# A change to a kernel

A Trainium2 kernel in raw Bass. Each change is traced through the code before it is run; then its result is given, and at the end why.

## The inputs

From the reference program:

~~~python
kernel_name = 'mk_seq_postln_d1_jaxref_r8_d81b5e'
_drawn_inputs = setup_inputs
def setup_inputs(seed: int=0):
    np.random.seed(seed)
    _w = jnp.asarray
    def _L0_attn_setup():
        import jax, jax.numpy as jnp
        import numpy as np
        D_MODEL = 128
        D_STATE = 128
        BATCH = 8
        SEQ = 512
        key = jax.random.key(seed)
        ks = jax.random.split(key, 10)
        s = 0.1
        return {'x': jax.random.normal(ks[0], (BATCH, SEQ, D_MODEL), dtype=jnp.float32), 'Wi': jax.random.normal(ks[1], (D_STATE, D_MODEL), dtype=jnp.float32) * 0.02, 'bi': jnp.zeros((D_STATE,), dtype=jnp.float32), 'Ws': jax.random.normal(ks[2], (D_STATE, D_MODEL), dtype=jnp.float32) * 0.02, 'bs': jnp.zeros((D_STATE,), dtype=jnp.float32), 'Wo': jax.random.normal(ks[3], (D_MODEL, D_STATE), dtype=jnp.float32) * 0.02, 'bo': jnp.zeros((D_MODEL,), dtype=jnp.float32), 'A': jax.random.normal(ks[4], (D_STATE, D_STATE), dtype=jnp.float32) * s, 'B': jax.random.normal(ks[5], (D_STATE, D_STATE), dtype=jnp.float32) * s, 'C': jax.random.normal(ks[6], (D_STATE, D_STATE), dtype=jnp.float32) * s}
    _L0_attn_in = _L0_attn_setup()
    def _L0_ffn_setup():
        import jax, jax.numpy as jnp
        import numpy as np
        DIM = 128
        HIDDEN = 384
        SCALE = 1.0 / 127.0
        def _dequant(w_int, dtype):
            return w_int.astype(dtype) * jnp.asarray(SCALE, dtype)
        key = jax.random.key(seed)
        k_x, k_g, k_u, k_d = jax.random.split(key, 4)
        x = jax.random.normal(k_x, (4, 256, DIM), dtype=jnp.float32)
        w_gate = jax.random.randint(k_g, (HIDDEN, DIM), -127, 128, dtype=jnp.int32)
        w_up = jax.random.randint(k_u, (HIDDEN, DIM), -127, 128, dtype=jnp.int32)
        w_down = jax.random.randint(k_d, (DIM, HIDDEN), -127, 128, dtype=jnp.int32)
        return {'x': x, 'w_gate': w_gate, 'w_up': w_up, 'w_down': w_down}
    _L0_ffn_in = _L0_ffn_setup()
    _d = {'L0_attn_x': _L0_attn_in['x'], 'L0_attn_Wi': _L0_attn_in['Wi'], 'L0_attn_bi': _L0_attn_in['bi'], 'L0_attn_Ws': _L0_attn_in['Ws'], 'L0_attn_bs': _L0_attn_in['bs'], 'L0_attn_Wo': _L0_attn_in['Wo'], 'L0_attn_bo': _L0_attn_in['bo'], 'L0_attn_A': _L0_attn_in['A'], 'L0_attn_B': _L0_attn_in['B'], 'L0_attn_C': _L0_attn_in['C'], 'L0_ffn_w_gate': _L0_ffn_in['w_gate'], 'L0_ffn_w_up': _L0_ffn_in['w_up'], 'L0_ffn_w_down': _L0_ffn_in['w_down']}
    _x0 = _d['L0_attn_x']
    _d['L0_attn_x'] = jax.random.normal(jax.random.fold_in(jax.random.key(seed), 1), (8, 512, 128), dtype=_x0.dtype)
    del _x0
    return _d
def setup_inputs(seed=0):
    import zlib
    import numpy as np
    out = dict(_drawn_inputs(seed))
    spreads = {'L0_attn_bi': (0.0, 0.1), 'L0_attn_bs': (0.0, 0.1), 'L0_attn_bo': (0.0, 0.1)}
    factors = {}
    for name, (base, spread) in spreads.items():
        noise = np.random.default_rng([zlib.crc32(name.encode()), seed]).standard_normal(out[name].shape)
        drawn = base * np.exp(spread * noise) if base else spread * noise
        out[name] = jnp.asarray(drawn.astype(out[name].dtype))
    for name, factor in factors.items():
        out[name] = (out[name] * factor).astype(out[name].dtype)
    return out
~~~

## The kernel

This version passes the check below. Parts that the changes do not touch are left out, as marked.

~~~python
import concourse.bass as bass
from concourse import mybir
from contextlib import ExitStack
BATCH, SEQ, D, HIDDEN = 8, 512, 128, 384
STEPS = 16
BLK = STEPS * BATCH
NBLK = SEQ // STEPS
HT = HIDDEN // D
EPS = 1e-5
SCALE = 1.0 / 127.0
RSQRT_MAGIC = 0x5F3759DF - 0x40000000 - 0x00400000
NEWTON = 3
X_EARLY = 8
X_CHUNKS = [(0, BLK), (BLK, 2 * BLK), (2 * BLK, 4 * BLK), (4 * BLK, X_EARLY * BLK),
            (X_EARLY * BLK, SEQ * BATCH)]
EARLY = 72
LATE = BLK - EARLY
TAIL_WARM = 4
EPS_COLUMN = (D * EPS) ** 0.5
WARM = 512
COLS = 32
HEAD = 40
def post_ln_recurrent_block(nc, x_t, w_chain, w_out, bo_row, w_gate_up, w_down, out):
    fp32, int32 = mybir.dt.float32, mybir.dt.int32
    ALU = mybir.AluOpType
    TANH = mybir.ActivationFunctionType.Tanh
    SQUARE = mybir.ActivationFunctionType.Square
    COPY = mybir.ActivationFunctionType.Copy
    ctx = ExitStack()
    with ctx:
        def sb(name, shape, dt=fp32):
            return ctx.enter_context(nc.sbuf_tensor(name, shape, dt))
        def bank(name):
            return ctx.enter_context(nc.psum_tensor(name, [128, 512], fp32))
        def sem(name):
            return ctx.enter_context(nc.semaphore(name))
# ... lines 37 to 41 left out
        C, Wo_T = wo[:, 0:D], wo[:, D:2 * D]
        bo_sb = sb("bo_sb", [1, D])
# ... lines 44 to 49 left out
        WoC_T = sb("WoC_T", [D, D])
        mix_x_T = sb("mix_x_T", [D, D])
# ... lines 52 to 54 left out
        out_bias = sb("out_bias", [D, D + 1])
        warm = nc.const_aps.tensor(1.0, [128, 512], mybir.dt.bfloat16)
        ones = sb("ones", [128, BLK])
        row0 = sb("row0", [128, BLK])
        ident = sb("ident", [128, 128])
        x_blk = sb("x_blk", [D, 2, BATCH + BLK])
        h = sb("h", [D, 2, BLK])
        x1 = sb("x1", [BLK, 2, D])
        x1_T = sb("x1_T", [D, BLK])
# ... lines 64 to 73 left out
        square_sum = sb("square_sum", [BLK, 3, 1])
        squares = sb("squares", [BLK, 3, D + 1])
        root = sb("root", [BLK, 6])
        mean_stats = sb("mean_stats", [D, 2, 6])
        mean_of = sb("mean_of", [D, 2, 2])
        wd_mean = sb("wd_mean", [D, HT])
        sum_T = sb("sum_T", [D, BLK])
        raw = sb("raw", [D, 2 * HT, LATE])
        scaled = sb("scaled", [D, 2 * HT, LATE])
        th_late = sb("th_late", [D, HT, LATE])
        gate_up = sb("gate_up", [D, HT, LATE])
        gt_early = sb("gt_early", [D, HT, EARLY])
        hid_last = sb("hid_last", [D, HT, BLK])
        pre = [bank("pre_even"), bank("pre_odd")]
        mix_bank = [bank("mix_even"), bank("mix_odd")]
        gate_ps, up_ps, down_ps = (bank(n) for n in ("gate_ps", "up_ps", "down_ps"))
        warm_ps = bank("warm_ps")
        def mix(parity):
            return mix_bank[parity][:, 0:D]
        def x1T(parity):
            return mix_bank[parity][:, D:D + BLK]
# ... lines 95 to 101 left out
        last_sum_T = pre[0][:, 0:BLK]
        late_sum = mix_bank[0][0:LATE, 0:D + 1]
        early_roots = mix_bank[1][:, D:D + EARLY]
        late_roots = mix_bank[1][:, 2 * D:2 * D + LATE]
        late_raw = pre[1][:, 0:2 * HT * LATE]
        last_down = warm_ps
        bwi_loaded, aws_loaded, wo_loaded, ffn_loaded = sem("bwi_loaded"), sem("aws_loaded"), sem("wo_loaded"), sem("ffn_loaded")
        x_loaded = [sem(f"x_loaded{i}") for i in range(len(X_CHUNKS))]
        consts_ready = sem("consts_ready")
        products = sem("products")
        folded = sem("folded")
        centred = sem("centred")
        weights_ready = sem("weights_ready")
# ... lines 115 to 118 left out
        mix_ready = sem("mix_ready")
        x1_ready = sem("x1_ready")
        x1T_ready, x1T_copied = sem("x1T_ready"), sem("x1T_copied")
        gate_ready, up_ready = sem("gate_ready"), sem("up_ready")
        th_ready = sem("th_ready")
        hid_ready = sem("hid_ready")
        down_ready = sem("down_ready")
        y_ready = sem("y_ready")
        y_stored = [sem("y_stored_even"), sem("y_stored_odd")]
        dve_step = sem("dve_step")
        var_ready, root_ready = sem("var_ready"), sem("root_ready")
        squares_ready = sem("squares_ready")
        sum_T_ready, sum_T_copied = sem("sum_T_ready"), sem("sum_T_copied")
        roots_spread = sem("roots_spread")
        raw_ready, raw_copied, scaled_ready = sem("raw_ready"), sem("raw_copied"), sem("scaled_ready")
        LAST = NBLK - 1
        block = ctx.enter_context(nc.Block())
        @block.sync
        def _(sp):
# ... lines 138 to 143 left out
            sp.dma_start(wo[:], w_out[:, :]).then_inc(wo_loaded, 16)
            sp.dma_start(bo_sb[:], bo_row[:, :]).then_inc(wo_loaded, 16)
            sp.wait_ge(h_ready, 4)
            sp.dma_start(wgu_int[:], w_gate_up[:, :]).then_inc(ffn_loaded, 16)
# ... lines 148 to 154 left out
            def store(k, parity):
                sp.wait_ge(y_ready, k + 2)
                sp.dma_start(out[bass.ds(k * BLK, BLK), :], y[:, parity, :]).then_inc(y_stored[parity], 16)
            store(0, 0)
# ... lines 159 to 171 left out
        def _(pool):
            nc.gpsimd.memset(ones[:], 1.0).then_inc(consts_ready, 1)
            pool.wait_ge(consts_ready, 1)
            nc.gpsimd.affine_select(out=ident[:], in_=ones[:], compare_op=ALU.is_equal, fill=0.0,
                                    base=0, pattern=[[-1, 128]],
                                    channel_multiplier=1).then_inc(consts_ready, 1)
            nc.gpsimd.affine_select(out=row0[:], in_=ones[:], compare_op=ALU.is_equal, fill=0.0,
                                    base=0, pattern=[[0, BLK]],
                                    channel_multiplier=1).then_inc(consts_ready, 1)
            nc.gpsimd.memset(out_bias[:], 0.0).then_inc(consts_ready, 1)
            pool.wait_ge(consts_ready, 4)
            nc.gpsimd.memset(minus_half[:], -0.5).then_inc(consts_ready, 1)
            nc.gpsimd.memset(stats_eps[:, :, 6:8], 0.0).then_inc(consts_ready, 1)
            nc.gpsimd.memset(stats_eps[:, :, 8:9], D * EPS).then_inc(consts_ready, 1)
            nc.gpsimd.memset(root[:], 0.0).then_inc(consts_ready, 1)
            nc.gpsimd.memset(out_bias[0:1, D:D + 1], EPS_COLUMN).then_inc(consts_ready, 1)
            pool.wait_ge(consts_ready, 9)
            def copy_x(k, parity, first=False):
                if not first:
                    pool.wait_ge(x_blk_used, k - 1)
                if first and parity == 0:
                    nc.gpsimd.tensor_copy(x_blk[:, parity, BATCH:BATCH + BLK],
                                          x_sb[:, 0:BLK]).then_inc(x_blk_ready, 1)
                else:
                    nc.gpsimd.tensor_copy(x_blk[:, parity, :],
                                          x_sb[:, bass.ds(k * BLK - BATCH, BATCH + BLK)]
                                          ).then_inc(x_blk_ready, 1)
            pool.wait_ge(x_loaded[0], 16)
            copy_x(0, 0, first=True)
            pool.wait_ge(x_loaded[1], 16)
            copy_x(1, 1, first=True)
            pool.wait_ge(x_loaded[2], 16)
            copy_x(2, 0)
            copy_x(3, 1)
            pool.wait_ge(x_loaded[3], 16)
            with nc.gpsimd.Fori(2, X_EARLY // 2) as j:
                copy_x(j * 2, 0)
# ... lines 209 to 223 left out
        def _(act):
# ... lines 225 to 237 left out
            def period(k, parity, ffn=True):
                for i in range(STEPS):
                    chain_tanh(k, i, parity)
                    if ffn and 10 <= i < 10 + HT:
                        gate_tanh(k - 1, i - 10)
# ... lines 243 to 248 left out
            for i in range(STEPS):
                chain_tanh(LAST, i, 1)
                if 9 <= i < 9 + HT:
                    gate_tanh(LAST - 1, i - 9)
            def square_sums(n, rows, v):
                nc.scalar.activation(squares[0:rows, n, :], v, SQUARE, scale=D ** -0.5,
                                     accum_out=square_sum[0:rows, n, :]).then_inc(squares_ready, 1)
            act.wait_ge(gate_ready, LAST + 1)
            nc.scalar.activation(th[:, :, 0:EARLY], gate_ps[:, 0:HT * BLK].rearrange(
                "p (j n) -> p j n", j=HT)[:, :, 0:EARLY], TANH, scale=0.5).then_inc(th_ready, 1)
            act.wait_ge(mix_ready, LAST + 2)
            square_sums(0, LATE, late_sum)
            act.wait_ge(raw_ready, 1)
            nc.scalar.activation(raw[:], late_raw.rearrange("p (j n) -> p j n", j=2 * HT),
                                 COPY).then_inc(raw_copied, 1)
            act.wait_ge(down_ready, LAST)
            square_sums(1, BLK, down_ps[:, 0:D + 1])
            act.wait_ge(scaled_ready, 1)
            nc.scalar.activation(th_late[:], scaled[:, 0:HT, :], TANH, scale=0.5).then_inc(th_ready, 1)
            act.wait_ge(down_ready, LAST + 1)
            square_sums(2, BLK, last_down[:, 0:D + 1])
        @block.tensor
        def _(pe):
            def mm(out, lhsT, rhs, start, stop):
                for c in range(0, D, COLS):
                    last = nc.tensor.matmul(out[c:c + COLS, :], lhsT[:, c:c + COLS], rhs,
                                            start=start, stop=stop, skip_group_check=True)
                return last
            def chain_step(k, i, parity):
                at = i * BATCH
                rhs = h[:, parity, at - BATCH:at] if i else h[:, 1 - parity, BLK - BATCH:BLK]
                pe.wait_ge(h_ready, k * STEPS + i)
                mm(z(k, i, parity), A_T, rhs, start=False,
                   stop=True).then_inc(z_ready, 1)
            def pre_x(k, parity):
                pe.wait_ge(x_blk_ready, k + 1)
                mm(pre[parity][:, 0:BLK], BWi_T, x_blk[:, parity, BATCH:BATCH + BLK],
                   start=True, stop=False)
            def pre_prev_x(parity):
                mm(pre[parity][:, 0:BLK], AWs_T, x_blk[:, parity, 0:BLK], start=False, stop=False)
            def pre_bias(parity):
                mm(pre[parity][:, 0:BLK], ident[:], z_wide[:], start=False, stop=True)
            def keep_warm(columns):
                mm(warm_ps[:, 0:columns], warm[:, 0:128], warm[:, 0:columns], start=True, stop=True)
            def mm_rows(out, lhsT, rhs, rows, start, stop):
                for c in range(0, rows, COLS):
                    d = min(c + COLS, rows)
                    last = nc.tensor.matmul(out[c:d, :], lhsT[:, c:d], rhs,
                                            start=start, stop=stop, skip_group_check=True)
                return last
            def mix_bias(parity):
                mm(mix(parity), row0[:], out_bias[:, 0:D], start=True, stop=False)
# ... lines 301 to 303 left out
            def mix_h(parity):
                mm(mix(parity), h[:, parity, :], WoC_T[:], start=False,
                   stop=True).then_inc(mix_ready, 1)
            def turn_x1(k, parity):
                pe.wait_ge(x1_ready, k + 1)
                mm(x1T(parity), x1[:, parity, :], ident[:], start=True,
                   stop=True).then_inc(x1T_ready, 1)
            def gate(k, j):
                pe.wait_ge(x1T_copied, k + 1)
                last = mm(gate_ps[:, j * BLK:(j + 1) * BLK], wgu[:, j * D:(j + 1) * D], x1_T[:],
                          start=True, stop=True)
                if j == HT - 1:
                    last.then_inc(gate_ready, 1)
            def up(j):
                last = mm(up_ps[:, j * BLK:(j + 1) * BLK], wgu[:, HIDDEN + j * D:HIDDEN + (j + 1) * D],
                          x1_T[:], start=True, stop=True)
                if j == HT - 1:
                    last.then_inc(up_ready, 1)
            def residual(k):
                pe.wait_ge(y_ready, k + 1)
                mm(down_ps[:, 0:D], x1_T[:], ident[:], start=True, stop=False)
            def down(k, j):
                pe.wait_ge(hid_ready, k + 1)
                if isinstance(k, int) and k == 0:
                    pe.wait_ge(weights_ready, 2)
                last = mm(down_ps[:, 0:D], hid[:, j, :], wd[:, j * D:(j + 1) * D],
                          start=False, stop=(j == HT - 1))
                if j == HT - 1:
                    last.then_inc(down_ready, 1)
            def period(k, parity, down_job=True):
                for i in range(STEPS):
                    chain_step(k, i, parity)
                    if not down_job and 1 <= i < 5:
                        keep_warm(WARM)
                    if i == 0:
                        mix_h(1 - parity)
                    if i == 1 and down_job:
                        residual(k - 2)
                    if 2 <= i < 2 + HT and down_job:
                        down(k - 2, i - 2)
                    if i == 5:
                        pre_x(k + 1, 1 - parity)
                    if i == 6:
                        turn_x1(k - 1, 1 - parity)
                    if i == 7:
                        pre_prev_x(1 - parity)
                    if i == 8:
                        if not down_job:
                            pe.wait_ge(weights_ready, 1)
                        gate(k - 1, 0)
                        gate(k - 1, 1)
                    if i == 9:
                        gate(k - 1, 2)
                    if 10 <= i < 10 + HT:
                        up(i - 10)
                    if i == 13:
                        pre_bias(1 - parity)
                    if i == 14:
                        mix_bias(parity)
                    if i == 15:
                        mix_x(parity)
# ... lines 365 to 379 left out
            for i in range(1, STEPS):
# ... lines 381 to 399 left out
                if i == 9:
                    pe.wait_ge(centred, 1)
                    mm(gate_ps[:, 0:D], C, Wo_T, start=True, stop=True).then_inc(products, 1)
                if i == 11:
                    pe.wait_ge(folded, 4)
                    mm(up_ps[:, 0:D], Ws, WoC_T[:], start=True, stop=True).then_inc(products, 1)
                if i == 12:
                    nc.tensor.matmul(down_ps[0:1, 0:D], bs_col, WoC_T[:], start=True, stop=True,
                                     skip_group_check=True).then_inc(products, 1)
                if i == 14:
                    pe.wait_ge(folded, 6)
                    mix_bias(0)
                if i == 15:
# ... lines 413 to 416 left out
                period(j * 2 + 1, 1)
                period(j * 2 + 2, 0)
            x_last = x_blk[:, 1, BATCH:BATCH + BLK]
            early_h, late_h = h[:, 1, 0:EARLY], h[:, 1, EARLY:BLK]
            def early(out, weights, j):
                return mm(out[:, j * BLK:j * BLK + EARLY], weights, x1_T[:, 0:EARLY], start=True, stop=True)
            def late(n, weights):
                return mm(late_raw[:, n * LATE:(n + 1) * LATE], weights, sum_T[:, EARLY:BLK],
                          start=True, stop=True)
            def spread_roots(out, n, rows):
                return mm(out, root[:, n:n + 1].to_broadcast([BLK, D]), ident[:, 0:rows], start=True, stop=True)
            def eps_column(out):
                return mm(out[:, D:D + 1], row0[:], out_bias[:, D:D + 1], start=True, stop=True)
            gate_w = [wgu[:, j * D:(j + 1) * D] for j in range(HT)]
            up_w = [wgu[:, HIDDEN + j * D:HIDDEN + (j + 1) * D] for j in range(HT)]
            for i in range(STEPS):
# ... lines 433 to 451 left out
                if i == 9:
                    mm_rows(mix(1), early_h, WoC_T[:], EARLY, start=False, stop=True).then_inc(mix_ready, 1)
                    mm(last_sum_T[:, 0:EARLY], WoC_T[:], early_h, start=False,
                       stop=True).then_inc(sum_T_ready, 1)
                if i == 10:
                    up(0)
                    up(1)
                if i == 11:
                    up(2)
                    mm_rows(late_sum, row0[:], out_bias[:], LATE, start=True, stop=False)
                if i == 12:
                    mm_rows(late_sum[:, 0:D], x_last[:, EARLY:BLK], mix_x_T[:], LATE, start=False, stop=False)
                    pe.wait_ge(y_ready, LAST)
                    eps_column(down_ps)
                    residual(LAST - 1)
                if i == 13:
                    pe.wait_ge(root_ready, 3)
                    spread_roots(early_roots, 2, EARLY).then_inc(roots_spread, 1)
                if i == 14:
                    keep_warm(WARM)
                if i == 15:
                    pe.wait_ge(x1T_copied, LAST + 1)
                    for j in range(HT):
                        last = early(gate_ps, gate_w[j], j)
                    last.then_inc(gate_ready, 1)
            pe.wait_ge(h_ready, SEQ)
            mm_rows(late_sum[:, 0:D], late_h, WoC_T[:], LATE, start=False, stop=True).then_inc(mix_ready, 1)
            mm(last_sum_T[:, EARLY:BLK], WoC_T[:], late_h, start=False, stop=True).then_inc(sum_T_ready, 1)
            pe.wait_ge(hid_ready, LAST)
            for j in range(HT):
                last = early(up_ps, up_w[j], j)
            last.then_inc(up_ready, 1)
            pe.wait_ge(sum_T_copied, 1)
            for n, weights in enumerate(gate_w + up_w):
                last = late(n, weights)
            last.then_inc(raw_ready, 1)
            for j in range(HT):
                down(LAST - 1, j)
            pe.wait_ge(root_ready, 4)
            spread_roots(late_roots, 3, LATE).then_inc(roots_spread, 1)
            for _ in range(TAIL_WARM):
                keep_warm(384)
            eps_column(last_down)
            pe.wait_ge(x1T_copied, LAST + 2)
            mm(last_down[:, 0:D], x1_T[:], ident[:], start=True, stop=False)
            for j in range(HT):
                pe.wait_ge(hid_ready, LAST + 2 + j)
                last = mm(last_down[:, 0:D], hid_last[:, j, :], wd[:, j * D:(j + 1) * D],
                          start=False, stop=(j == HT - 1))
            last.then_inc(down_ready, 1)
        @block.vector
        def _(dve):
            class Counter:
                at = 0
            def signal(ins):
                Counter.at = Counter.at + 1
                ins.then_inc(dve_step, 1)
                return Counter.at
            def scratch(n):
                return mv[:, n, 0:1], mv[:, n, 1:2], rs[:, n, 0:1], rs[:, n, 1:2], rs[:, n, 3:4]
            def root_pair(n):
                return rs[:, n, 1:3]
            def ln_stats(v, n):
                return signal(nc.vector.bn_stats(stats[:, n, :], v))
            def ln_moments(n, before):
                dve.wait_ge(dve_step, before)
                if not isinstance(before, int):
                    nc.vector.nop(nofuse=True)
                return signal(nc.vector.bn_aggr(mv[:, n, :], stats[:, n, :]))
# ... lines 521 to 560 left out
            LN_OPS = 5 + 2 * NEWTON
            def norm1(k, parity):
                dve.wait_ge(mix_ready, k + 1)
                v = mix(parity)
                ln_out(x1[:, parity, :], v, 0, ln_root(0, ln_stats(v, 0)), x1_ready)
            def copy_x1T(k, parity):
                dve.wait_ge(x1T_ready, k + 1)
                nc.vector.tensor_copy(x1_T[:], x1T(parity)).then_inc(x1T_copied, 1)
            def tiles(ps):
                return ps[:, 0:HT * BLK].rearrange("p (j n) -> p j n", j=HT)
            def gated_tiles(k):
                dve.wait_ge(th_ready, HT * (k + 1))
                return signal(nc.vector.scalar_tensor_tensor(
                    out=gt[:], in0=th[:], scalar=1.0, in1=tiles(gate_ps), op0=ALU.add, op1=ALU.mult))
            def hidden_tiles(k, gated):
                dve.wait_ge(dve_step, gated)
                dve.wait_ge(up_ready, k + 1)
                nc.vector.tensor_tensor(hid[:], gt[:], tiles(up_ps), ALU.mult).then_inc(hid_ready, 1)
            def hidden(k):
                hidden_tiles(k, gated_tiles(k))
            def norm2(k, parity, stored=None, down_ps=down_ps):
                dve.wait_ge(down_ready, k + 1)
                v = down_ps[:, 0:D]
# ... lines 584 to 587 left out
            dve.wait_ge(products, 1)
            nc.vector.tensor_copy(BWi_T, gate_ps[:, 0:D]).then_inc(folded, 1)
            dve.wait_ge(products, 2)
            nc.vector.tensor_copy(AWs_T, up_ps[:, 0:D]).then_inc(folded, 1)
            dve.wait_ge(products, 3)
            z_copied = signal(nc.vector.tensor_copy(z_col[:], down_ps[:, 0:1]))
            dve.wait_ge(consts_ready, 9)
            dve.wait_ge(dve_step, z_copied)
            nc.vector.tensor_scalar(z_wide[:], ones[:], z_col[:], None, ALU.mult).then_inc(folded, 1)
            dve.sem_inc(y_ready, 1)
            def without_mean(v, n):
                rows = v.shape[0]
                at = signal(nc.vector.bn_stats(mean_stats[0:rows, n, :], v))
                dve.wait_ge(dve_step, at)
                at = signal(nc.vector.bn_aggr(mean_of[0:rows, n, :], mean_stats[0:rows, n, :]))
                dve.wait_ge(dve_step, at)
                return nc.vector.tensor_scalar(v, v, mean_of[0:rows, n, 0:1], None, ALU.subtract)
            dve.wait_ge(wo_loaded, 32)
            without_mean(Wo_T, 0).then_inc(centred, 1)
            bo_centred = signal(without_mean(bo_sb[:], 1))
            dve.wait_ge(products, 4)
            nc.vector.tensor_copy(WoC_T[:], gate_ps[:, 0:D]).then_inc(folded, 1)
            dve.wait_ge(products, 5)
            nc.vector.scalar_tensor_tensor(out=mix_x_T[:], in0=ident[:], scalar=-1.0 / D,
                                           in1=up_ps[:, 0:D], op0=ALU.add, op1=ALU.add).then_inc(folded, 1)
            dve.wait_ge(products, 6)
            dve.wait_ge(dve_step, bo_centred)
            nc.vector.tensor_tensor(out_bias[0:1, 0:D], bo_sb[:], down_ps[0:1, 0:D],
                                    ALU.add).then_inc(folded, 1)
            dve.wait_ge(ffn_loaded, 32)
            nc.vector.tensor_scalar(wgu[:], wgu_int[:], SCALE, None, ALU.mult).then_inc(weights_ready, 1)
            wd_scaled = signal(nc.vector.tensor_scalar(wd[:], wd_int[:], SCALE, 0.5, ALU.mult, ALU.mult))
            wd_tiles = wd[:].rearrange("p (j n) -> p j n", j=HT)
            norm1(0, 0)
            copy_x1T(0, 0)
            dve.wait_ge(dve_step, wd_scaled)
            at = signal(nc.vector.tensor_reduce(wd_mean[:], wd_tiles, mybir.AxisListType.X, ALU.add))
            dve.wait_ge(dve_step, at)
            at = signal(nc.vector.tensor_scalar(wd_mean[:], wd_mean[:], -1.0 / D, None, ALU.mult))
            dve.wait_ge(dve_step, at)
            nc.vector.tensor_tensor(wd_tiles, wd_tiles, wd_mean[:].to_broadcast([D, HT, D]),
                                    ALU.add).then_inc(weights_ready, 1)
            hidden(0)
            norm1(1, 1)
            copy_x1T(1, 1)
# ... lines 633 to 640 left out
            def period(k, parity, stored):
                norm1(k - 1, 1 - parity)
                copy_x1T(k - 1, 1 - parity)
                norm2(k - 2, parity, stored)
                hidden(k - 1)
# ... lines 646 to 650 left out
            period(LAST - 1, 0, NBLK // 2 - 2)
            def last_stats(n, rows, v):
                at = signal(nc.vector.bn_stats(stats_eps[0:rows, n, 0:6], v))
                dve.wait_ge(dve_step, at)
                nc.vector.bn_aggr(mean_var[0:rows, n, :], stats_eps[0:rows, n, :]).then_inc(var_ready, 1)
            def times_root(dst, v, n):
                dve.wait_ge(root_ready, n + 1)
                return nc.vector.tensor_tensor(dst, v, root[:, n:n + 1].to_broadcast([BLK, D]), ALU.mult)
            def by_tiles(roots, tiles, columns):
                return roots.rearrange("p (j n) -> p j n", j=1).to_broadcast([D, tiles, columns])
            dve.wait_ge(mix_ready, LAST)
            last_stats(0, BLK, mix(0))
            times_root(x1[:, 0, :], mix(0), 0).then_inc(x1_ready, 1)
            dve.wait_ge(down_ready, LAST - 1)
            last_stats(1, BLK, down_ps[:, 0:D])
            copy_x1T(LAST - 1, 0)
            dve.wait_ge(y_stored[1], 16 * (NBLK // 2 - 2))
            times_root(y[:, 1, :], down_ps[:, 0:D], 1).then_inc(y_ready, 1)
            dve.wait_ge(mix_ready, LAST + 1)
            last_stats(2, EARLY, mix(1)[0:EARLY, :])
            dve.wait_ge(sum_T_ready, 1)
            early_sum = signal(nc.vector.tensor_copy(sum_T[:, 0:EARLY], last_sum_T[:, 0:EARLY]))
            gated = gated_tiles(LAST - 1)
            dve.wait_ge(dve_step, early_sum)
            dve.wait_ge(roots_spread, 1)
            nc.vector.tensor_tensor(x1_T[:, 0:EARLY], sum_T[:, 0:EARLY], early_roots,
                                    ALU.mult).then_inc(x1T_copied, 1)
            hidden_tiles(LAST - 1, gated)
            dve.wait_ge(sum_T_ready, 2)
            nc.vector.tensor_copy(sum_T[:, EARLY:BLK], last_sum_T[:, EARLY:BLK]).then_inc(sum_T_copied, 1)
            dve.wait_ge(th_ready, HT * LAST + 1)
            gated = signal(nc.vector.scalar_tensor_tensor(
                out=gt_early[:], in0=th[:, :, 0:EARLY], scalar=1.0, in1=tiles(gate_ps)[:, :, 0:EARLY],
                op0=ALU.add, op1=ALU.mult))
            dve.wait_ge(dve_step, gated)
            dve.wait_ge(up_ready, LAST + 1)
            nc.vector.tensor_tensor(hid_last[:, :, 0:EARLY], gt_early[:], tiles(up_ps)[:, :, 0:EARLY],
                                    ALU.mult).then_inc(hid_ready, 1)
            dve.wait_ge(raw_copied, 1)
            dve.wait_ge(roots_spread, 2)
            nc.vector.tensor_tensor(scaled[:, 0:HT, :], raw[:, 0:HT, :], by_tiles(late_roots, HT, LATE),
                                    ALU.mult).then_inc(scaled_ready, 1)
            at = signal(nc.vector.tensor_tensor(scaled[:, HT:2 * HT, :], raw[:, HT:2 * HT, :],
                                                by_tiles(late_roots, HT, LATE), ALU.mult))
            dve.wait_ge(scaled_ready, 1)
            dve.wait_ge(dve_step, at)
            multiplied = signal(nc.vector.tensor_tensor(gate_up[:], scaled[:, 0:HT, :], scaled[:, HT:2 * HT, :],
                                                        ALU.mult))
            dve.wait_ge(sum_T_copied, 1)
            nc.vector.tensor_tensor(x1_T[:, EARLY:BLK], sum_T[:, EARLY:BLK], late_roots,
                                    ALU.mult).then_inc(x1T_copied, 1)
            dve.wait_ge(dve_step, multiplied)
            dve.wait_ge(th_ready, HT * LAST + 2)
            for j in range(HT):
                nc.vector.scalar_tensor_tensor(out=hid_last[:, j, EARLY:BLK], in0=th_late[:, j, :], scalar=1.0,
                                               in1=gate_up[:, j, :], op0=ALU.add,
                                               op1=ALU.mult).then_inc(hid_ready, 1)
            dve.wait_ge(y_stored[0], 16 * (NBLK // 2 - 1))
            times_root(y[:, 0, :], down_ps[:, 0:D], 4).then_inc(y_ready, 1)
            dve.wait_ge(y_stored[1], 16 * (NBLK // 2 - 1))
            times_root(y[:, 1, :], last_down[:, 0:D], 5).then_inc(y_ready, 1)
def kernel(L0_attn_x, L0_attn_Wi, L0_attn_bi, L0_attn_Ws, L0_attn_bs, L0_attn_Wo, L0_attn_bo,
           L0_attn_A, L0_attn_B, L0_attn_C, L0_ffn_w_gate, L0_ffn_w_up, L0_ffn_w_down):
    import numpy as np
    import concourse.bacc as bacc
    from concourse.bass_utils import run_bass_kernel_spmd
    cat = np.concatenate
    arrays = {
        "x_t": np.ascontiguousarray(np.transpose(L0_attn_x, (2, 1, 0))).reshape(D, SEQ * BATCH),
        "w_chain": cat([np.transpose(L0_attn_A), np.transpose(L0_attn_B), L0_attn_Wi, L0_attn_Ws,
                        np.reshape(L0_attn_bs, (D, 1)), np.reshape(L0_attn_bi, (D, 1))], axis=1),
        "w_out": cat([L0_attn_C, np.transpose(L0_attn_Wo)], axis=1),
        "bo_row": np.reshape(L0_attn_bo, (1, D)),
        "w_gate_up": cat([np.transpose(L0_ffn_w_gate), np.transpose(L0_ffn_w_up)], axis=1),
        "w_down": np.transpose(np.reshape(np.transpose(L0_ffn_w_down), (HT, D, D)), (1, 0, 2)).reshape(D, HT * D),
    }
    arrays = {n: np.ascontiguousarray(a) for n, a in arrays.items()}
    nc = bacc.Bacc("TRN2", target_bir_lowering=False, num_devices=1)
    ins = [nc.dram_tensor(n, a.shape, mybir.dt.from_np(a.dtype), kind="ExternalInput").ap()
           for n, a in arrays.items()]
    out = nc.dram_tensor("out", (SEQ * BATCH, D), mybir.dt.float32, kind="ExternalOutput").ap()
    post_ln_recurrent_block(nc, *ins, out)
    r = run_bass_kernel_spmd(nc, [arrays], core_ids=[0])
    rows = r.results[0]["out"]
    return np.ascontiguousarray(np.transpose(np.reshape(rows, (SEQ, BATCH, D)), (1, 0, 2)))
~~~

## The check

Each version is built for the chip and then run in the instruction-level simulator with its race detector on. The run must end, and the outputs must be finite and agree with the reference within bounds. A version can fail by a data race, a semaphore race, a deadlock, NaN or inf, wrong values, a read of memory that it has not written, or a refusal by the build. The simulator fills memory that was never written with NaN and refuses most reads of bytes that still belong to an earlier tile. The race detector takes semaphore waits and drains, with what follows from them, as order. Queue order serves between TensorE's matmuls and transposes, except in the row-tile case below; on another engine it does not order a compute instruction's write after an earlier compute instruction's read, whatever the distance. It also counts as data races, when nothing orders them, two engines on one PSUM bank and 32-partition quadrant, reads included; two matmuls from different row tiles of one tiling mode into one bank and quadrant; and two Pool instructions in which different Q7 cores both read or both write the same 16 partitions, the cores being counted from each operand's start partition. A wait on an engine's compute instruction covers its earlier compute instructions. Most reads of SBUF or PSUM bytes last written under another tensor's name are refused, padding included.

## Change 1, to the kernel above

~~~diff
--- before.py
+++ after.py
@@ -15,7 +15,6 @@
             (X_EARLY * BLK, SEQ * BATCH)]
 EARLY = 72
 LATE = BLK - EARLY
-TAIL_WARM = 4
 EPS_COLUMN = (D * EPS) ** 0.5
 WARM = 512
 COLS = 32
@@ -56,7 +55,8 @@
         warm = nc.const_aps.tensor(1.0, [128, 512], mybir.dt.bfloat16)
         ones = sb("ones", [128, BLK])
         row0 = sb("row0", [128, BLK])
-        ident = sb("ident", [128, 128])
+        idents = sb("idents", [128, 256])
+        ident, late_last = idents[:, 0:128], idents[:, LATE:LATE + 128]
         x_blk = sb("x_blk", [D, 2, BATCH + BLK])
         h = sb("h", [D, 2, BLK])
         x1 = sb("x1", [BLK, 2, D])
@@ -74,14 +74,13 @@
         square_sum = sb("square_sum", [BLK, 3, 1])
         squares = sb("squares", [BLK, 3, D + 1])
         root = sb("root", [BLK, 6])
-        mean_stats = sb("mean_stats", [D, 2, 6])
-        mean_of = sb("mean_of", [D, 2, 2])
-        wd_mean = sb("wd_mean", [D, HT])
-        sum_T = sb("sum_T", [D, BLK])
-        raw = sb("raw", [D, 2 * HT, LATE])
-        scaled = sb("scaled", [D, 2 * HT, LATE])
+        wo_sum, bo_sum, wd_sum = sb("wo_sum", [D, 1]), sb("bo_sum", [1, 1]), sb("wd_sum", [D, HT])
+        sum_T = sb("sum_T", [D, EARLY])
+        x1_last = sb("x1_last", [D, BLK])
+        last_eps = sb("last_eps", [BLK, 1])
+        raw_gate, raw_both = sb("raw_gate", [D, HT, LATE]), sb("raw_both", [D, HT, LATE])
+        gate_late, both_late = sb("gate_late", [D, HT, LATE]), sb("both_late", [D, HT, LATE])
         th_late = sb("th_late", [D, HT, LATE])
-        gate_up = sb("gate_up", [D, HT, LATE])
         gt_early = sb("gt_early", [D, HT, EARLY])
         hid_last = sb("hid_last", [D, HT, BLK])
         pre = [bank("pre_even"), bank("pre_odd")]
@@ -103,7 +102,8 @@
         late_sum = mix_bank[0][0:LATE, 0:D + 1]
         early_roots = mix_bank[1][:, D:D + EARLY]
         late_roots = mix_bank[1][:, 2 * D:2 * D + LATE]
-        late_raw = pre[1][:, 0:2 * HT * LATE]
+        late_gate = pre[1][:, 0:HT * LATE]
+        late_up = mix_bank[0][:, 2 * D:2 * D + HT * LATE]
         last_down = warm_ps
         bwi_loaded, aws_loaded, wo_loaded, ffn_loaded = sem("bwi_loaded"), sem("aws_loaded"), sem("wo_loaded"), sem("ffn_loaded")
         x_loaded = [sem(f"x_loaded{i}") for i in range(len(X_CHUNKS))]
@@ -130,7 +130,8 @@
         squares_ready = sem("squares_ready")
         sum_T_ready, sum_T_copied = sem("sum_T_ready"), sem("sum_T_copied")
         roots_spread = sem("roots_spread")
-        raw_ready, raw_copied, scaled_ready = sem("raw_ready"), sem("raw_copied"), sem("scaled_ready")
+        late_gate_ready, raw_copied, gate_scaled = sem("late_gate_ready"), sem("raw_copied"), sem("gate_scaled")
+        last_eps_ready = sem("last_eps_ready")
         LAST = NBLK - 1
         block = ctx.enter_context(nc.Block())
         @block.sync
@@ -172,20 +173,22 @@
         def _(pool):
             nc.gpsimd.memset(ones[:], 1.0).then_inc(consts_ready, 1)
             pool.wait_ge(consts_ready, 1)
-            nc.gpsimd.affine_select(out=ident[:], in_=ones[:], compare_op=ALU.is_equal, fill=0.0,
-                                    base=0, pattern=[[-1, 128]],
-                                    channel_multiplier=1).then_inc(consts_ready, 1)
+            for at in (0, 128):
+                nc.gpsimd.affine_select(out=idents[:, at:at + 128], in_=ones[:], compare_op=ALU.is_equal,
+                                        fill=0.0, base=0, pattern=[[-1, 128]],
+                                        channel_multiplier=1).then_inc(consts_ready, 1)
             nc.gpsimd.affine_select(out=row0[:], in_=ones[:], compare_op=ALU.is_equal, fill=0.0,
                                     base=0, pattern=[[0, BLK]],
                                     channel_multiplier=1).then_inc(consts_ready, 1)
             nc.gpsimd.memset(out_bias[:], 0.0).then_inc(consts_ready, 1)
-            pool.wait_ge(consts_ready, 4)
+            pool.wait_ge(consts_ready, 5)
             nc.gpsimd.memset(minus_half[:], -0.5).then_inc(consts_ready, 1)
             nc.gpsimd.memset(stats_eps[:, :, 6:8], 0.0).then_inc(consts_ready, 1)
             nc.gpsimd.memset(stats_eps[:, :, 8:9], D * EPS).then_inc(consts_ready, 1)
             nc.gpsimd.memset(root[:], 0.0).then_inc(consts_ready, 1)
             nc.gpsimd.memset(out_bias[0:1, D:D + 1], EPS_COLUMN).then_inc(consts_ready, 1)
-            pool.wait_ge(consts_ready, 9)
+            nc.gpsimd.memset(last_eps[:], EPS_COLUMN).then_inc(consts_ready, 1)
+            pool.wait_ge(consts_ready, 11)
             def copy_x(k, parity, first=False):
                 if not first:
                     pool.wait_ge(x_blk_used, k - 1)
@@ -258,13 +261,14 @@
                 "p (j n) -> p j n", j=HT)[:, :, 0:EARLY], TANH, scale=0.5).then_inc(th_ready, 1)
             act.wait_ge(mix_ready, LAST + 2)
             square_sums(0, LATE, late_sum)
-            act.wait_ge(raw_ready, 1)
-            nc.scalar.activation(raw[:], late_raw.rearrange("p (j n) -> p j n", j=2 * HT),
+            act.wait_ge(late_gate_ready, 1)
+            nc.scalar.activation(raw_gate[:], late_gate.rearrange("p (j n) -> p j n", j=HT),
                                  COPY).then_inc(raw_copied, 1)
+            for j in range(HT):
+                act.wait_ge(gate_scaled, j + 1)
+                nc.scalar.activation(th_late[:, j, :], gate_late[:, j, :], TANH, scale=0.5).then_inc(th_ready, 1)
             act.wait_ge(down_ready, LAST)
             square_sums(1, BLK, down_ps[:, 0:D + 1])
-            act.wait_ge(scaled_ready, 1)
-            nc.scalar.activation(th_late[:], scaled[:, 0:HT, :], TANH, scale=0.5).then_inc(th_ready, 1)
             act.wait_ge(down_ready, LAST + 1)
             square_sums(2, BLK, last_down[:, 0:D + 1])
         @block.tensor
@@ -290,10 +294,15 @@
                 mm(pre[parity][:, 0:BLK], ident[:], z_wide[:], start=False, stop=True)
             def keep_warm(columns):
                 mm(warm_ps[:, 0:columns], warm[:, 0:128], warm[:, 0:columns], start=True, stop=True)
-            def mm_rows(out, lhsT, rhs, rows, start, stop):
-                for c in range(0, rows, COLS):
+            def mm_rows(out, lhsT, rhs, rows, start, stop, first=0):
+                for c in range(first, rows, COLS):
                     d = min(c + COLS, rows)
                     last = nc.tensor.matmul(out[c:d, :], lhsT[:, c:d], rhs,
+                                            start=start, stop=stop, skip_group_check=True)
+                return last
+            def mm_halves(out, lhsT, rhs, start, stop):
+                for c in range(0, D, 2 * COLS):
+                    last = nc.tensor.matmul(out[c:c + 2 * COLS, :], lhsT[:, c:c + 2 * COLS], rhs,
                                             start=start, stop=stop, skip_group_check=True)
                 return last
             def mix_bias(parity):
@@ -417,16 +426,17 @@
                 period(j * 2 + 1, 1)
                 period(j * 2 + 2, 0)
             x_last = x_blk[:, 1, BATCH:BATCH + BLK]
+            late_x = x_last[:, EARLY:BLK]
             early_h, late_h = h[:, 1, 0:EARLY], h[:, 1, EARLY:BLK]
-            def early(out, weights, j):
-                return mm(out[:, j * BLK:j * BLK + EARLY], weights, x1_T[:, 0:EARLY], start=True, stop=True)
-            def late(n, weights):
-                return mm(late_raw[:, n * LATE:(n + 1) * LATE], weights, sum_T[:, EARLY:BLK],
-                          start=True, stop=True)
+            done = BLK - 2 * BATCH
+            def early(out, weights, j, product):
+                return product(out[:, j * BLK:j * BLK + EARLY], weights, x1_last[:, 0:EARLY],
+                               start=True, stop=True)
+            def late(out, weights, j):
+                return mm_halves(out[:, j * LATE:(j + 1) * LATE], weights, x1_last[:, EARLY:BLK],
+                                 start=True, stop=True)
             def spread_roots(out, n, rows):
                 return mm(out, root[:, n:n + 1].to_broadcast([BLK, D]), ident[:, 0:rows], start=True, stop=True)
-            def eps_column(out):
-                return mm(out[:, D:D + 1], row0[:], out_bias[:, D:D + 1], start=True, stop=True)
             gate_w = [wgu[:, j * D:(j + 1) * D] for j in range(HT)]
             up_w = [wgu[:, HIDDEN + j * D:HIDDEN + (j + 1) * D] for j in range(HT)]
             for i in range(STEPS):
@@ -460,40 +470,45 @@
                     up(2)
                     mm_rows(late_sum, row0[:], out_bias[:], LATE, start=True, stop=False)
                 if i == 12:
-                    mm_rows(late_sum[:, 0:D], x_last[:, EARLY:BLK], mix_x_T[:], LATE, start=False, stop=False)
-                    pe.wait_ge(y_ready, LAST)
-                    eps_column(down_ps)
-                    residual(LAST - 1)
+                    mm_rows(late_sum[:, 0:D], late_x, mix_x_T[:], LATE, start=False, stop=False)
                 if i == 13:
                     pe.wait_ge(root_ready, 3)
                     spread_roots(early_roots, 2, EARLY).then_inc(roots_spread, 1)
+                    pe.wait_ge(y_ready, LAST)
+                    mm(down_ps[:, D:D + 1], row0[:], out_bias[:, D:D + 1], start=True, stop=True)
+                    residual(LAST - 1)
                 if i == 14:
-                    keep_warm(WARM)
+                    mm_rows(late_sum[:, 0:D], late_h, WoC_T[:], COLS, start=False, stop=True)
+                    mm(last_sum_T[:, EARLY:done], WoC_T[:], h[:, 1, EARLY:done], start=False, stop=True)
                 if i == 15:
                     pe.wait_ge(x1T_copied, LAST + 1)
                     for j in range(HT):
-                        last = early(gate_ps, gate_w[j], j)
+                        last = early(gate_ps, gate_w[j], j, mm)
                     last.then_inc(gate_ready, 1)
             pe.wait_ge(h_ready, SEQ)
-            mm_rows(late_sum[:, 0:D], late_h, WoC_T[:], LATE, start=False, stop=True).then_inc(mix_ready, 1)
-            mm(last_sum_T[:, EARLY:BLK], WoC_T[:], late_h, start=False, stop=True).then_inc(sum_T_ready, 1)
+            mm_rows(late_sum[:, 0:D], late_h, WoC_T[:], LATE, start=False, stop=True,
+                    first=COLS).then_inc(mix_ready, 1)
+            mm(last_sum_T[:, done:BLK], WoC_T[:], h[:, 1, done:BLK], start=False,
+               stop=True).then_inc(sum_T_ready, 1)
             pe.wait_ge(hid_ready, LAST)
             for j in range(HT):
-                last = early(up_ps, up_w[j], j)
+                last = early(up_ps, up_w[j], j, mm_halves)
             last.then_inc(up_ready, 1)
             pe.wait_ge(sum_T_copied, 1)
-            for n, weights in enumerate(gate_w + up_w):
-                last = late(n, weights)
-            last.then_inc(raw_ready, 1)
+            for j in range(HT):
+                last = late(late_gate, gate_w[j], j)
+            last.then_inc(late_gate_ready, 1)
+            pe.wait_ge(squares_ready, 1)
+            for j in range(HT):
+                last = late(late_up, up_w[j], j)
+            last.then_inc(up_ready, 1)
+            pe.wait_ge(root_ready, 4)
+            spread_roots(late_roots, 3, LATE).then_inc(roots_spread, 1)
+            pe.wait_ge(last_eps_ready, 1)
+            mm(last_down[:, D:D + 1], late_last, last_eps[:], start=True, stop=True)
+            mm_halves(last_down[:, 0:D], x1_last[:], ident, start=True, stop=False)
             for j in range(HT):
                 down(LAST - 1, j)
-            pe.wait_ge(root_ready, 4)
-            spread_roots(late_roots, 3, LATE).then_inc(roots_spread, 1)
-            for _ in range(TAIL_WARM):
-                keep_warm(384)
-            eps_column(last_down)
-            pe.wait_ge(x1T_copied, LAST + 2)
-            mm(last_down[:, 0:D], x1_T[:], ident[:], start=True, stop=False)
             for j in range(HT):
                 pe.wait_ge(hid_ready, LAST + 2 + j)
                 last = mm(last_down[:, 0:D], hid_last[:, j, :], wd[:, j * D:(j + 1) * D],
@@ -591,20 +606,21 @@
             nc.vector.tensor_copy(AWs_T, up_ps[:, 0:D]).then_inc(folded, 1)
             dve.wait_ge(products, 3)
             z_copied = signal(nc.vector.tensor_copy(z_col[:], down_ps[:, 0:1]))
-            dve.wait_ge(consts_ready, 9)
+            dve.wait_ge(consts_ready, 11)
             dve.wait_ge(dve_step, z_copied)
             nc.vector.tensor_scalar(z_wide[:], ones[:], z_col[:], None, ALU.mult).then_inc(folded, 1)
             dve.sem_inc(y_ready, 1)
-            def without_mean(v, n):
-                rows = v.shape[0]
-                at = signal(nc.vector.bn_stats(mean_stats[0:rows, n, :], v))
-                dve.wait_ge(dve_step, at)
-                at = signal(nc.vector.bn_aggr(mean_of[0:rows, n, :], mean_stats[0:rows, n, :]))
-                dve.wait_ge(dve_step, at)
-                return nc.vector.tensor_scalar(v, v, mean_of[0:rows, n, 0:1], None, ALU.subtract)
+            def column_sum(total, v):
+                return signal(nc.vector.tensor_reduce(total, v, mybir.AxisListType.X, ALU.add))
+            def without_mean(v, total, before):
+                dve.wait_ge(dve_step, before)
+                return nc.vector.scalar_tensor_tensor(out=v, in0=total.to_broadcast(list(v.shape)),
+                                                      scalar=-1.0 / D, in1=v, op0=ALU.mult, op1=ALU.add)
             dve.wait_ge(wo_loaded, 32)
-            without_mean(Wo_T, 0).then_inc(centred, 1)
-            bo_centred = signal(without_mean(bo_sb[:], 1))
+            at = column_sum(wo_sum[:], Wo_T)
+            bo_at = column_sum(bo_sum[:], bo_sb[:])
+            without_mean(Wo_T, wo_sum[:], at).then_inc(centred, 1)
+            bo_centred = signal(without_mean(bo_sb[:], bo_sum[:], bo_at))
             dve.wait_ge(products, 4)
             nc.vector.tensor_copy(WoC_T[:], gate_ps[:, 0:D]).then_inc(folded, 1)
             dve.wait_ge(products, 5)
@@ -621,12 +637,7 @@
             norm1(0, 0)
             copy_x1T(0, 0)
             dve.wait_ge(dve_step, wd_scaled)
-            at = signal(nc.vector.tensor_reduce(wd_mean[:], wd_tiles, mybir.AxisListType.X, ALU.add))
-            dve.wait_ge(dve_step, at)
-            at = signal(nc.vector.tensor_scalar(wd_mean[:], wd_mean[:], -1.0 / D, None, ALU.mult))
-            dve.wait_ge(dve_step, at)
-            nc.vector.tensor_tensor(wd_tiles, wd_tiles, wd_mean[:].to_broadcast([D, HT, D]),
-                                    ALU.add).then_inc(weights_ready, 1)
+            without_mean(wd_tiles, wd_sum[:], column_sum(wd_sum[:], wd_tiles)).then_inc(weights_ready, 1)
             hidden(0)
             norm1(1, 1)
             copy_x1T(1, 1)
@@ -656,8 +667,6 @@
             def times_root(dst, v, n):
                 dve.wait_ge(root_ready, n + 1)
                 return nc.vector.tensor_tensor(dst, v, root[:, n:n + 1].to_broadcast([BLK, D]), ALU.mult)
-            def by_tiles(roots, tiles, columns):
-                return roots.rearrange("p (j n) -> p j n", j=1).to_broadcast([D, tiles, columns])
             dve.wait_ge(mix_ready, LAST)
             last_stats(0, BLK, mix(0))
             times_root(x1[:, 0, :], mix(0), 0).then_inc(x1_ready, 1)
@@ -665,19 +674,20 @@
             last_stats(1, BLK, down_ps[:, 0:D])
             copy_x1T(LAST - 1, 0)
             dve.wait_ge(y_stored[1], 16 * (NBLK // 2 - 2))
+            nc.vector.nop(nofuse=True)
             times_root(y[:, 1, :], down_ps[:, 0:D], 1).then_inc(y_ready, 1)
             dve.wait_ge(mix_ready, LAST + 1)
             last_stats(2, EARLY, mix(1)[0:EARLY, :])
             dve.wait_ge(sum_T_ready, 1)
-            early_sum = signal(nc.vector.tensor_copy(sum_T[:, 0:EARLY], last_sum_T[:, 0:EARLY]))
+            early_sum = signal(nc.vector.tensor_copy(sum_T[:], last_sum_T[:, 0:EARLY]))
             gated = gated_tiles(LAST - 1)
             dve.wait_ge(dve_step, early_sum)
             dve.wait_ge(roots_spread, 1)
-            nc.vector.tensor_tensor(x1_T[:, 0:EARLY], sum_T[:, 0:EARLY], early_roots,
+            nc.vector.tensor_tensor(x1_last[:, 0:EARLY], sum_T[:], early_roots,
                                     ALU.mult).then_inc(x1T_copied, 1)
             hidden_tiles(LAST - 1, gated)
             dve.wait_ge(sum_T_ready, 2)
-            nc.vector.tensor_copy(sum_T[:, EARLY:BLK], last_sum_T[:, EARLY:BLK]).then_inc(sum_T_copied, 1)
+            nc.vector.tensor_copy(x1_last[:, EARLY:BLK], last_sum_T[:, EARLY:BLK]).then_inc(sum_T_copied, 1)
             dve.wait_ge(th_ready, HT * LAST + 1)
             gated = signal(nc.vector.scalar_tensor_tensor(
                 out=gt_early[:], in0=th[:, :, 0:EARLY], scalar=1.0, in1=tiles(gate_ps)[:, :, 0:EARLY],
@@ -686,28 +696,39 @@
             dve.wait_ge(up_ready, LAST + 1)
             nc.vector.tensor_tensor(hid_last[:, :, 0:EARLY], gt_early[:], tiles(up_ps)[:, :, 0:EARLY],
                                     ALU.mult).then_inc(hid_ready, 1)
+            dve.wait_ge(root_ready, 4)
+            nc.vector.scalar_tensor_tensor(out=last_eps[0:LATE, :], in0=square_sum[0:LATE, 0, :],
+                                           scalar=EPS_COLUMN, in1=root[0:LATE, 3:4], op0=ALU.mult,
+                                           op1=ALU.mult).then_inc(last_eps_ready, 1)
             dve.wait_ge(raw_copied, 1)
+            nc.vector.nop(nofuse=True)
+            dve.wait_ge(up_ready, LAST + 2)
+            both = signal(nc.vector.tensor_tensor(raw_both[:], raw_gate[:], late_up.rearrange(
+                "p (j n) -> p j n", j=HT), ALU.mult))
             dve.wait_ge(roots_spread, 2)
-            nc.vector.tensor_tensor(scaled[:, 0:HT, :], raw[:, 0:HT, :], by_tiles(late_roots, HT, LATE),
-                                    ALU.mult).then_inc(scaled_ready, 1)
-            at = signal(nc.vector.tensor_tensor(scaled[:, HT:2 * HT, :], raw[:, HT:2 * HT, :],
-                                                by_tiles(late_roots, HT, LATE), ALU.mult))
-            dve.wait_ge(scaled_ready, 1)
-            dve.wait_ge(dve_step, at)
-            multiplied = signal(nc.vector.tensor_tensor(gate_up[:], scaled[:, 0:HT, :], scaled[:, HT:2 * HT, :],
-                                                        ALU.mult))
-            dve.wait_ge(sum_T_copied, 1)
-            nc.vector.tensor_tensor(x1_T[:, EARLY:BLK], sum_T[:, EARLY:BLK], late_roots,
-                                    ALU.mult).then_inc(x1T_copied, 1)
-            dve.wait_ge(dve_step, multiplied)
-            dve.wait_ge(th_ready, HT * LAST + 2)
             for j in range(HT):
+                nc.vector.tensor_tensor(gate_late[:, j, :], raw_gate[:, j, :], late_roots,
+                                        ALU.mult).then_inc(gate_scaled, 1)
+            def both_scaled(j):
+                dve.wait_ge(dve_step, both)
+                return signal(nc.vector.tensor_tensor(both_late[:, j, :], raw_both[:, j, :], late_roots, ALU.mult))
+            def hid_late(j, scaled):
+                dve.wait_ge(dve_step, scaled)
+                nc.vector.nop(nofuse=True)
+                dve.wait_ge(th_ready, HT * LAST + 2 + j)
                 nc.vector.scalar_tensor_tensor(out=hid_last[:, j, EARLY:BLK], in0=th_late[:, j, :], scalar=1.0,
-                                               in1=gate_up[:, j, :], op0=ALU.add,
+                                               in1=both_late[:, j, :], op0=ALU.add,
                                                op1=ALU.mult).then_inc(hid_ready, 1)
+            first, second = both_scaled(0), both_scaled(1)
+            hid_late(0, first)
+            third = both_scaled(2)
+            hid_late(1, second)
+            hid_late(2, third)
             dve.wait_ge(y_stored[0], 16 * (NBLK // 2 - 1))
+            nc.vector.nop(nofuse=True)
             times_root(y[:, 0, :], down_ps[:, 0:D], 4).then_inc(y_ready, 1)
             dve.wait_ge(y_stored[1], 16 * (NBLK // 2 - 1))
+            nc.vector.nop(nofuse=True)
             times_root(y[:, 1, :], last_down[:, 0:D], 5).then_inc(y_ready, 1)
 def kernel(L0_attn_x, L0_attn_Wi, L0_attn_bi, L0_attn_Ws, L0_attn_bs, L0_attn_Wo, L0_attn_bo,
            L0_attn_A, L0_attn_B, L0_attn_C, L0_ffn_w_gate, L0_ffn_w_up, L0_ffn_w_down):
~~~

### Trace

1. The hunks in order.
 - `TAIL_WARM` is removed.
 - `ident` becomes a slice of `idents` [128,256]; `late_last` = columns LATE..LATE+127, that is 56..183.
 - Tiles: `wo_sum`, `bo_sum`, `wd_sum`, `x1_last`, `last_eps`, `raw_gate`, `raw_both`, `gate_late`, `both_late` are new; `sum_T` shrinks to EARLY = 72 columns.
 - `late_raw` splits into `late_gate` (pre[1], columns 0..167) and `late_up` (mix_bank[0], columns 256..423).
 - Semaphores: `late_gate_ready`, `gate_scaled` and `last_eps_ready` replace `raw_ready` and `scaled_ready`.
 - Pool: one more `affine_select` and one more memset; thresholds 5 and 11.
 - Act: copies the gate only, then three tanh.
 - PE: `mm_halves`, `first=`, work moved into steps 13 and 14, new tail.
 - DVE: `without_mean` rewritten; new tail order.

2. Names and counts. `ident[:]` on a slice is an AP indexed again, which is legal. The Pool increments are ones 1, two idents 3, row0 4, out_bias 5, then six memsets 11. Waits on `consts_ready` elsewhere: DVE is changed to 11. Does a hidden PE wait use 9? Lines 365 to 399 are left out and unchanged, so a PE wait of 9 would cover the first nine Pool increments: ident, row0 and out_bias zero are covered. `out_bias[0:1, D:D+1]` is increment 10, but PE reads that column only in the tail, after `folded` 6, and DVE passed 11 before the out_bias add. `root` memset is increment 9 and is first needed late. Act's reads of `stats_eps` are earlier increments. This closes.

3. Do the two `affine_select` writes overlap one another? They write disjoint columns 0..127 and 128..255 on the same cores and both read `ones`. Partition ownership is identical, so no Pool cross-core conflict exists.

4. `late_last` arithmetic. Column c of `late_last` is idents column 56+c. For c < 72 it is ident column 56+c; for c ≥ 72 it is second-ident column c-72. So out[c] = last_eps[56+c] for c < 72 and last_eps[c-72] for c ≥ 72. Row c ≥ 72 of the last block is late row c-72, 0..55, whose eps DVE writes in `last_eps[0:LATE]`; rows 56..127 keep EPS_COLUMN. Early rows get EPS_COLUMN. The mapping is right.

5. Is the late algebra right? `x1_last[:, EARLY:BLK]` holds unscaled late sums. LayerNorm is scale-invariant: y computed from s times the row equals the original if eps is scaled by s². `square_sum[0]` is var plus EPS_COLUMN²/D = var + EPS. The Act scale D^-0.5 squared gives sum/D, and EPS_COLUMN²/D = EPS, so square_sum = var + eps = 1/root². The residual row is unscaled, t = x1/root. FFN output must be the true FFN divided by root. Then the eps column must be EPS_COLUMN/root = EPS_COLUMN·sqrt(square_sum) = EPS_COLUMN·square_sum·root. That is the code.
 The hidden value needs (tanh+1)·gate·up/root = (tanh+1)·(rawg·r)·(rawu·r)/r = (tanh+1)·rawg·rawu·r. `both_late` = raw_both·late_roots, exactly one r. Tanh takes `gate_late` = rawg·r. Correct. The output y = t·root5, with root5 from square_sums 2 over D+1 columns. Correct.

6. `without_mean`: v + total·(-1/D), with total broadcast. For `wd_tiles`, shape [D,HT,D], `wd_sum[:].to_broadcast([D,HT,D])` as in the old `wd_mean`. `wo_sum` [D,1] to [128,128], `bo_sum` [1,1] to [1,128]. The inputs wait through `dve_step`. `without_mean(Wo_T, ..., at)` waits at its own count and the bo step waits on `bo_at`. In-place elementwise with in1 = out is aligned. The reduce of `wd_tiles` is evaluated as an argument after `wait_ge(dve_step, wd_scaled)`. The write to `Wo_T` after the reduce's read is ordered by the wait. Good.

7. `x1_last` early half is written under `x1T_copied`; PE reads after LAST+1. The late half is written after `sum_T_ready` 2 and read after `sum_T_copied`. The residual `mm_halves(last_down, x1_last[:], ident)` follows both waits. Formerly `x1_T` needed no overwrite; now residual(LAST-1) at step 13 reads `x1_T` untouched. `x1T_copied` LAST+2 is no longer incremented and no longer waited for.

8. PSUM banks by hand. `late_up` lies in mix_bank[0], the bank of `late_sum`. PE writes `late_up` after `squares_ready` 1, covering Act's read of `late_sum`. Do other readers of mix_bank[0] remain? x1T(0) was read by copy_x1T(LAST-1), long before. DVE's read of `late_up` waits on `up_ready` LAST+2. The counts: the periods give LAST by k = LAST-1, the early up gives LAST+1, late up LAST+2. Does a later PE write enter mix_bank[0]? None is printed. The first_mm clears only bits.
 Step 14 writes `late_sum` rows 0..31 with lhsT `late_h[:, 0:32]`, which is h columns 72..103 = steps 9..12, needing h_ready through step 12. chain_step at 14 waits `h_ready` ≥ LAST·16+14, so columns up to 112 exist: `done` = 112. Both reads are covered if chain_step precedes in step 14; lines 433 to 451 are left out, but the i = 13 step waits at least 13 steps, that is columns <104, and the head of the loop body conventionally holds the chain step. The mm up to 112 needs 14 steps done.

9. `last_sum_T` is pre[0]. At step 14 PE writes pre[0] columns 72..111. Does DVE read pre[0] then? DVE copies `last_sum_T[:, 0:EARLY]` after `sum_T_ready` 1, issued at step 9. What orders that read before the PE write at step 14? Formerly the second write came after `h_ready` SEQ, past `x1T_copied` LAST+1 at step 15. Now that wait is at 15, after the write.
 Step 13: `pe.wait_ge(root_ready, 3)` needs root 2, which needs last_stats(2), which DVE issues before the sum_T copy; that does not cover it. `pe.wait_ge(y_ready, LAST)`: y_ready starts at 1 by sem_inc, and y(k) raises it to k+2; LAST-2's times_root gives LAST. That times_root is also before last_stats(2). residual(LAST-1) waits `y_ready` LAST, the same. chain_step waits on `h_ready` from Act.

10. Could Act carry the order? Act's chain tanh at steps 9..11 runs gate_tanh(LAST-1). Where is an Act wait on the DVE's copy? DVE after last_stats(2): waits `sum_T_ready`, copies with `dve_step`, then gated_tiles waits `th_ready`. Who waits on `dve_step`? Only DVE in the printed lines. The roots on the left-out lines wait on `var_ready`, incremented before the copy. `gate_ps` is rewritten at step 15 after `x1T_copied`. So the PE write at step 14 to pre[0] columns 72..111, all four quadrants, and DVE's read of columns 0..71, same bank and quadrants, have no printed order.

11. Could h chain order it? h steps 10..14 wait z_ready, which PE increments, and Act writes h. z for LAST sits in pre[1]; unrelated to DVE. No DVE step joins that chain. Left-out line contents (433 to 451, chain_tanh, power) are unchanged; they could only cover DVE's copy through `sum_T_copied`, `x1T_copied` or `dve_step`. `sum_T_copied` comes much later than step 14.

12. Remaining places. `late_gate` in pre[1] is written after `h_ready` SEQ. late_roots in mix_bank[1]: PE writes after root 4; DVE's early_roots read closed before `x1T_copied`. down(LAST-1) waits `hid_ready` LAST. last_down eps: warm_ps is used by PE alone. mm_halves against mm: 64-column versus 32-column tiles, same row tile, queue order. hid_late has its waits; th_ready LAST·3+2+j matches three tanh.

13. The forecast ranks the pre[0] sharing first: DVE's copy of early columns against PE's step-14 matmul in one bank and quadrants, unordered by any printed wait. The rest holds, and the arithmetic is right, so a PSUM bank conflict reported as a data race is expected, with the left-out step lines as the remaining doubt.

Verdict before the run: it fails with a data race (chance of passing: 20 in 100).

### Result

The version failed with a data race.

~~~text
PsumBankConflict: PSUM bank conflict (core 0): PE WRITE(pre_even) and the earlier DVE READ(pre_even) both use PSUM bank 0, partitions 0-31, and nothing orders them: the earlier instruction is DVE instruction #823 and engine PE is only synchronized with DVE instructions through #822.
Prior Instruction I-2185 : DVE TensorCopy wait:S[sum_T_ready]>=1 out=[dt.float32@sum_T_set:[[72, 128], [1, 72]]] in=[dt.float32@pre_even_set:[[512, 128], [1, 72]]]  update:S[dve_step]++1
Current Instruction I-1629 :  PE Matmult out=[dt.float32@pre_even_set+72:[[512, 32], [1, 40]]] in=[dt.float32@h_set+200:[[256, 128], [1, 40]], dt.float32@WoC_T_set:[[128, 128], [1, 32]]] start_tensor_calc=False stop_tensor_calc=True tile_size=(128, 32) tile_position=(0, 0) 
~~~

## Trying a fix

Step 9 found it. DVE #823, I-2185, is the `early_sum` copy from `pre_even`; I-1629 is the step-14 matmul at column 72. PE knows DVE only through #822, `last_stats(2)`. The copy must signal `sum_T_copied` 1 to PE; the late copy becomes 2.

~~~diff
--- before.py
+++ after.py
@@ -480,4 +480,5 @@
                 if i == 14:
                     mm_rows(late_sum[:, 0:D], late_h, WoC_T[:], COLS, start=False, stop=True)
+                    pe.wait_ge(sum_T_copied, 1)
                     mm(last_sum_T[:, EARLY:done], WoC_T[:], h[:, 1, EARLY:done], start=False, stop=True)
                 if i == 15:
@@ -495,5 +496,5 @@
                 last = early(up_ps, up_w[j], j, mm_halves)
             last.then_inc(up_ready, 1)
-            pe.wait_ge(sum_T_copied, 1)
+            pe.wait_ge(sum_T_copied, 2)
             for j in range(HT):
                 last = late(late_gate, gate_w[j], j)
@@ -680,7 +681,7 @@
             last_stats(2, EARLY, mix(1)[0:EARLY, :])
             dve.wait_ge(sum_T_ready, 1)
-            early_sum = signal(nc.vector.tensor_copy(sum_T[:], last_sum_T[:, 0:EARLY]))
+            nc.vector.tensor_copy(sum_T[:], last_sum_T[:, 0:EARLY]).then_inc(sum_T_copied, 1)
             gated = gated_tiles(LAST - 1)
-            dve.wait_ge(dve_step, early_sum)
+            dve.wait_ge(sum_T_copied, 1)
             dve.wait_ge(roots_spread, 1)
             nc.vector.tensor_tensor(x1_last[:, 0:EARLY], sum_T[:], early_roots,
~~~

PE now waits for the early copy before writing `pre_even` again. The copy needs only step 9's signals, so no cycle forms. The second `sum_T_copied` increment follows PE's `sum_T_ready` 2, after the first wait; the tail waits for 2. `dve_step` loses one increment and its counter drops with it. The remaining risk is a second fault in the rewritten tail, or a left-out line using these counts. Chance of passing: 82 in 100.

The patched version passed the check.

The run confirms that the `sum_T_copied` waits close the race and that the new counts hold; it was not run on a chip. The patch cures the fault. The step-14 matmul now waits for the copy. The matmul could instead follow the `x1T_copied` wait at step 15. The forecast's "needs only step 9's signals" is too narrow: earlier DVE lines also wait on `root_ready` and `y_stored[1]`.

## Why change 1 failed

Columns do not matter: by the check's rule and the Trainium skill's PSUM page, bank and quadrant decide. In the old kernel the write to columns 72 to 127 came after `pe.wait_ge(h_ready, SEQ)`, behind the step-15 wait `pe.wait_ge(x1T_copied, LAST + 1)`, which covered the copy.

On a chip, overlapping accesses raise PSUM_COLLISION and can give the reader wrong data. Whether they would overlap in time here is not run.

The trace in hindsight. Steps 9 and 10 decided it, and they hold. In step 7, "Formerly `x1_T` needed no overwrite" is false: the old tail wrote the last block into `x1_T[:, 0:EARLY]` and `x1_T[:, EARLY:BLK]`. The next clause, that residual(LAST-1) finds `x1_T` untouched, is sound, since the early half now goes to `x1_last`. Step 12's "warm_ps is used by PE alone" is too wide: Act and DVE read that bank at the end as `last_down`. Step 2 credits Act with the reads of `stats_eps`; the printed reader is DVE's `bn_aggr` in `last_stats`. Step 11's claim that left-out lines could cover the copy only through three semaphores is too narrow: DVE also raises `hid_ready` after the copy, though PE's printed wait for its value LAST comes after step 15. None of these changes the fault. Steps 2, 8, 10 and 11 leaned on left-out lines; the failing run settles that none of those orders PE behind the copy. The patched version's pass shows, for the simulator only, no further race or deadlock and values within the bounds, which agrees with the eps mapping, the scaling algebra and the counts of steps 2 to 6 and 12.

To carry over. When a matmul is issued earlier, list the semaphore waits it moves ahead of, and check whether one of them ordered another engine's read or write of the same PSUM bank and quadrant, even in other columns.
